# A change to a kernel

A Trainium2 kernel in raw Bass. Each change is traced through the code before it is run; then its result is given, and at the end why.

## The inputs

The reference program's inputs, by name, type and shape:

~~~text
x: float32 [6250, 64]
src: int32 [206250]
dst: int32 [206250]
edge_type_8: int32 [206250]
edge_weight: float32 [206250]
L0_gnn_conv_W: float32 [4, 64, 64]
L0_gnn_conv_b: float32 [4, 64]
L0_gnn_att_W: float32 [4, 1, 128]
L0_gnn_conv_nw: float32 [4, 64]
L0_gnn_conv_nb: float32 [4, 64]
L0_gnn_hid_W: float32 [4, 64, 64]
L0_gnn_hid_b: float32 [4, 64]
L0_gnn_hid_nw: float32 [4, 64]
L0_gnn_hid_nb: float32 [4, 64]
L1_gnn_head_w: float32 [64]
L1_gnn_head_b: float32 [1]
L1_gnn_tail_w: float32 [64]
L1_gnn_tail_b: float32 [1]
L1_gnn_rel_w: float32 [8]
L2_gnn_W1_root: float32 [64, 64]
L2_gnn_W1_rel: float32 [64, 64]
L2_gnn_b1: float32 [64]
L2_gnn_W2_root: float32 [64, 64]
L2_gnn_W2_rel: float32 [64, 64]
L2_gnn_b2: float32 [64]
~~~

## The kernel

This version passes the check below. Parts that the changes do not touch are left out, as marked.

~~~python
from contextlib import ExitStack
import concourse.bass as bass
from concourse import mybir
F32 = mybir.dt.float32
BF16 = mybir.dt.bfloat16
U8 = mybir.dt.uint8
FP8 = mybir.dt.float8e4
I32 = mybir.dt.int32
U16 = mybir.dt.uint16
ALU = mybir.AluOpType
ACT = mybir.ActivationFunctionType
AX = mybir.AxisListType.X
P = 128
N = 6250
F = 64
E = 206250
NB = -(-N // P)
NP = NB * P
LAST = N - (NB - 1) * P
TT = -(-E // P)
TF = 1620
EP = P * TF
LAYERS = 4
NTYPES = 8
CH = 27
NCH = TF // CH
OR = 4
PB = 9
NBK = CH // PB
TC = 108
LO = 112
H1 = 7
H2 = 8
HI = H1 * H2
BELOW = -2.0 ** 126
WIN = P
KC = 64
NCHUNK = TT * P // KC
NREC = EP // KC
KCOL = -(-NREC // P)
# ... lines 41 to 52 stand in the diff
FMAX = 3.4028234e38
ONE_FP8 = 56.0
# ... lines 55 to 61 left out
ALL = [(0, NB)]
PARTS = [(0, 12), (12, 24), (24, 36), (36, NB)]
# ... lines 64 to 70 stand in the diff
        def sb(name, shape, dt=F32):
            return ctx.enter_context(nc.sbuf_tensor(name, shape, dt))
        def sem(name):
            return ctx.enter_context(nc.semaphore(name))
        def dram(name, shape, dt=F32):
            return nc.dram_tensor(name, shape, dt, kind="Internal").ap()
# ... lines 77 to 84 left out
        rowptr_d = dram("rowptr_d", (LO * HI + 16,))
        x_d = dram("x_d", (NP, F))
        rel_d = dram("rel_d", (P, TF))
        lo_d = dram("lo_d", (EP,), U8)
        hi_d = dram("hi_d", (EP,), U8)
# ... lines 90 to 96 stand in the diff
        V = sb("V", [P, NB, F])
        arena = space[:, 0:19360]
        flats = space[:, 19360:22600].rearrange("p (a t) -> p a t", a=2)
        cont = space[:, 22600:24220]
        reset = space[:, 24220:25840]
        U = space[:, 25840:34988]
        xT = space[:, 34988:41276]
        ident = sb("ident", [P, P])
        iota_row = sb("iota_row", [P, WIN])
# ... lines 106 to 111 left out
        table = sb("table", [P, 3, HI], BF16)
# ... lines 113 to 143 left out
        slot_rel = sb("slot_rel", [P, NRB])
        slot_rec = sb("slot_rec", [P, NRB], I32)
        slot_base = sb("slot_base", [1, NRB], I32)
# ... lines 147 to 151 left out
        VF = V[:, :, :].rearrange("p j f -> p (j f)")
# ... lines 153 to 156 left out
        def view(at, n, dt=F32):
            v = arena[:, at:at + n]
            return v if dt == F32 else v.bitcast(dt)
        at = 0
# ... lines 161 to 164 left out
        at = 4 * TF
# ... lines 166 to 171 left out
        dig = [xT[0:TC, i * (TF // TC) * P:(i + 1) * (TF // TC) * P] for i in range(3)]
        recs = view(3456, NRB * KC)
        lo_row = view(8192, NRB * KC // 2, BF16)
        hi_row = view(10560, NRB * KC // 2, BF16)
        wrow = view(12928, NRB * KC)
# ... lines 177 to 197 stand in the diff
        place = view(at, 4 * P).rearrange("p (h w) -> p h w", h=4); at += 4 * P
        rowsum = view(at, 2 * F).rearrange("p (h f) -> p h f", h=2); at += 2 * F
        pieces = space[:, at:at + 3 * NB * F // 2].bitcast(BF16).rearrange("p (k x) -> p k x", k=3); at += 3 * NB * F // 2
        left = arena[:, 0:NB * F]
        assert at <= 23148
        dstrows = xT[:, 0:NB * P].bitcast(I32)
        def share(at, n, dt=F32):
# ... lines 205 to 216 left out
        at = 1920 + KCOL * NRB // 2
# ... lines 218 to 221 left out
        every = share(at, P // 2, BF16); at += P // 2
        present = share(at, NRB // 2, BF16); at += NRB // 2
        onesc = share(at, NRB); at += NRB
        run = share(at, 4 * NRB).rearrange("p (s b) -> p s b", s=4); at += 4 * NRB
        assert at <= 3840
# ... lines 227 to 233 stand in the diff
        thirds = [psum[:, i, 0:3 * F].rearrange("p (k f) -> p f k", k=3) for i in range(2)]
        memz = sem("memz"); padz = sem("padz"); padded = sem("padded"); loaded = sem("loaded")
# ... lines 236 to 260 left out
        square_me = sem("square_me"); squared = sem("squared"); next_ready = sem("next_ready"); next_loaded = sem("next_loaded"); half_ready = sem("half_ready"); counted = sem("counted"); pe_ok = sem("pe_ok"); sp_ok = sem("sp_ok"); digits_ready = sem("digits_ready")
# ... lines 262 to 265 left out
        key_present = sem("key_present"); run_psum = sem("run_psum"); slot_ready = sem("slot_ready"); slot_psum = sem("slot_psum")
        rec_ready = sem("rec_ready"); rec_rows = sem("rec_rows"); lo_rows = sem("lo_rows"); hi_rows = sem("hi_rows")
# ... lines 268 to 278 stand in the diff
        place_ready = sem("place_ready"); placed = sem("placed"); merged = sem("merged")
        NXG = -(-NB // 4)
# ... lines 281 to 283 left out
        block = ctx.enter_context(nc.Block())
# ... lines 285 to 288 left out
        def _(sp):
            sp.wait_ge(padz, 2)
            for k, (pad, full) in enumerate(pads):
                sp.dma_start(pad[0:E].rearrange("(a b) -> a b", a=125), full.rearrange("(a b) -> a b", a=125)).then_inc(padded, 16)
# ... lines 293 to 374 left out
            def pick_loads(k):
# ... lines 376 to 381 left out
                with sp.Fori(1, NCH // OR) as i:
                    for h in range(OR):
                        sp.wait_ge(pick_psum, i * OR + (k * NCH - (OR - 1 - h)))
                        sp.sem_inc(sp_ok, 1)
                        sp.dma_start(ohr[:, h, :], onehots[bass.ds(i * OR + h, 1)].rearrange("a p e -> (a p) e")).then_inc(oh_loaded[h], 16)
            def heads_in(n):
                sp.wait_ge(heads_done, ENDS_PER * (n + 1))
                sp.dma_start(zF, heads_d.rearrange("(p t) a -> p (t a)", t=TF)).then_inc(heads_loaded, 16)
            def scan_out(n, tile):
                sp.wait_ge(scan_ready, n + 1)
                sp.dma_start(scans_d.rearrange("(p t) a -> p (t a)", t=TF), tile).then_inc(scan_stored, 16)
            for k in range(LAYERS):
# ... lines 394 to 396 left out
                if k == 0:
                    sp.wait_ge(slot_ready, 1)
                    with nc.allow_non_contiguous_dma(reason="columns of halves of blocks"):
                        for table, halves in ((slot_rec, half_rec), (slot_dst, half_dst)):
# ... lines 401 to 409 stand in the diff
            sp.dma_start(V[0:LAST, NB - 1, :], tail).then_inc(x_back, 16)
# ... lines 411 to 416 left out
            with nc.allow_non_contiguous_dma(reason="columns of halves of blocks"):
# ... lines 418 to 434 stand in the diff
                    sp.dma_start(adj8[:, h, :], adj_d[h]).then_inc(adj_loaded[h], 16)
                with sp.Fori(1, NRB // 2) as i:
                    for h in range(2):
                        sp.wait_ge(cast_act, i * 2 + (n * NRB - 1 + h))
                        sp.wait_ge(cast_dve, i * 2 + (n * NRB - 1 + h))
                        sp.sem_inc(sp_ok, 1)
                        sp.dma_start(adj8[:, h, :], adj_d[bass.ds(i * 2 + h, 1)].rearrange("b p x -> (b p) x")).then_inc(adj_loaded[h], 16)
# ... lines 442 to 453 stand in the diff
            sp.dma_start(tail, X[0:LAST, NB - 1, :]).then_inc(out_stored, 16)
            sp.wait_ge(out_stored, 32)
        @block.gpsimd
        def _(pool):
            nc.gpsimd.iota(iota_row[:, :], pattern=[[1, WIN]], base=0, channel_multiplier=0,
# ... lines 459 to 486 left out
            def gather_chunks(out, table, each):
                for b in range(NRB):
                    nc.gpsimd.indirect_dma_start(out=out[:, b * each:(b + 1) * each], out_offset=None, in_=table,
                                                 in_offset=bass.IndirectOffsetOnAxis(ap=half_rec[:, b:b + 1], axis=0)).then_inc(
                                                     rec_rows if table is rec_d else weight_rows[b // 8], 16)
            for k in range(LAYERS):
# ... lines 493 to 498 left out
                if k == 1:
                    gather_chunks(wrow, ew_pad.rearrange("(c e) -> c e", e=KC), KC)
            scatter_heads(LAYERS)
            pool.wait_ge(wt_psum, NWT)
            pool.wait_ge(scan_stored, 16 * (LAYERS + 1))
# ... lines 504 to 509 stand in the diff
            act.wait_ge(memz, 3)
            for c in range(TF // TC):
                act.wait_ge(low_psum, c + 1)
                nc.scalar.copy(srcR[:, c * P:(c + 1) * P], tb[c % 2][0:TC, 0:P]).then_inc(low_copied, 1)
            for g in range(4):
                act.wait_ge(bb_psum, g + 1)
                nc.scalar.copy(base_bc[:, g * (TT // 4):(g + 1) * (TT // 4)], pb[g][:, 0:TT // 4]).then_inc(bb_copied, 1)
# ... lines 517 to 537 left out
            for k in range(LAYERS):
# ... lines 539 to 541 left out
                if k == 1:
                    act.wait_ge(rec_rows, 16 * NRB)
                    nc.scalar.copy(lo_row.rearrange("p (b e) -> p b e", e=KC), rec_lo).then_inc(lo_rows, 1)
                    for g in range(CODES):
                        n = min(8, NDB - 8 * (g // 2)) * P
                        at = (g // 2) * 8 * P
                        act.wait_ge(code_psum, g + 1)
                        nc.scalar.copy((loT if g % 2 == 0 else hiT)[:, at:at + n], pb[g % 4].bitcast(BF16)[:, 0:n]).then_inc(code_read, 1)
# ... lines 550 to 552 left out
            root(ALL)
# ... lines 554 to 594 stand in the diff
            def block_step(n, q, r, before, load=True):
                if before >= 2 or n:
                    act.wait_ge(applied, q * 4 + (n * NRB + r - 1))
                if load:
                    act.wait_ge(adj_loaded[r % 2], q * 32 + 16 * (n * (NRB // 2) + r // 2 + 1))
                    nc.scalar.copy(adjb[:, r % 2, 0:HALF], adj8[:, r % 2, 0:HALF]).then_inc(cast_act, 1)
            for n in range(2):
                if n == 0:
                    for h in range(2):
                        act.wait_ge(adj_stored[h], 16 * NDB)
# ... lines 605 to 617 left out
        def _(pe):
            pe.wait_ge(identz, 2)
            pe.wait_ge(loaded, 16 * NLOAD)
            for l in range(LAYERS):
                mm = nc.tensor.matmul(pb[4][0:F + 1, 2 * l:2 * l + 2], convw[:, l, :], attw[:, l, :], start=True, stop=True)
            for l in range(LAYERS):
                mm = nc.tensor.transpose(pb[5][0:F + 1, l * F:(l + 1) * F], hidw[:, l, :], ident[0:F, 0:F])
            for l in range(2):
                mm = nc.tensor.transpose(pb[5][0:F + 1, (LAYERS + l) * F:(LAYERS + l + 1) * F], rootw[:, l, :], ident[0:F, 0:F])
            for l in range(2):
                mm = nc.tensor.transpose(pb[4][0:F, 128 + l * F:128 + (l + 1) * F], relsw[:, l, :], ident[0:F, 0:F])
# ... lines 629 to 690 left out
            def products(n, weights, more=None):
                for g in range(NMG):
                    if g >= 6:
                        pe.wait_ge(mm_read, n * NMG + g - 5)
                    for j in range(8 * g, min(8 * g + 8, NB)):
                        o = pb[g % 6][:, (j - 8 * g) * F:(j - 8 * g + 1) * F]
                        mm = nc.tensor.matmul(o, xT[0:F + 1, j * P:(j + 1) * P], weights, start=True, stop=more is None)
                        if more is not None:
                            mm = nc.tensor.matmul(o, acc[0:F, j * P:(j + 1) * P], more, start=False, stop=True)
                    mm.then_inc(mm_psum, 1)
            def slots():
                pe.wait_ge(key_onehot, 1)
                for k in range(KCOL):
                    mm = nc.tensor.matmul(pb[5][:, 0:NRB], keylo[:, k, :], keyhi[:, k, :], start=(k == 0), stop=(k == KCOL - 1))
# ... lines 705 to 710 left out
            def codes():
                pe.wait_ge(lo_rows, 1)
                pe.wait_ge(hi_rows, 1)
                for g in range(CODES):
                    if g >= 4:
                        pe.wait_ge(code_read, g - 3)
                    row = lo_row if g % 2 == 0 else hi_row
                    for q in range(8 * (g // 2), min(8 * (g // 2) + 8, NDB)):
                        mm = nc.tensor.transpose(pb[g % 4].bitcast(BF16)[:, (q % 8) * P:(q % 8 + 1) * P], row[:, q * P:(q + 1) * P], ident_bf[:, :])
                    mm.then_inc(code_psum, 1)
                pe.wait_ge(code_read, CODES)
            def weights(n):
                for q in range(NWT):
# ... lines 724 to 729 left out
                    for j in range(4 * q, min(4 * q + 4, NDB)):
                        mm = nc.tensor.transpose(pb[q % 4][:, (j - 4 * q) * P:(j - 4 * q + 1) * P], wrow[:, j * P:(j + 1) * P], ident[:, :])
# ... lines 732 to 750 left out
            for n in range(3):
# ... lines 752 to 814 stand in the diff
                    pe.wait_ge(cast_dve, q * 4 + (n * NRB + r + 1))
                    if before >= 2 or n:
                        pe.wait_ge(row_ready, q * 4 + (n * NRB + r - 1))
                    for a in range(NB):
                        mm = nc.tensor.matmul(pb[r % 2][:, 0:3 * F].rearrange("p (k f) -> p k f", k=3), adjb[:, r % 2, a * P:(a + 1) * P],
                                              pieces[:, :, a * F:(a + 1) * F], start=(a == 0), stop=(a == NB - 1))
                    mm.then_inc(applied, 1)
                if before >= 1:
# ... lines 823 to 827 left out
                    nc.tensor.matmul(pb[2 + o][0:F, 0:P], rowsum[:, o % 2, :], place[:, o, :], start=True, stop=True).then_inc(placed, 1)
            def blocks(n):
# ... lines 830 to 832 left out
                with pe.Fori(1, NRB // 4) as q:
                    for r in range(4):
                        block_step(n, q, r, 4 + r)
# ... lines 836 to 842 stand in the diff
                        pe.wait_ge(at_read, n * (NB // 7) + g - 5)
                    for j in range(7):
                        mm = nc.tensor.transpose(pb[g % 6][:, j * M:(j + 1) * M], acc[0:M, (7 * g + j) * P:(7 * g + j + 1) * P],
                                                 ident[0:M, 0:M])
                    mm.then_inc(at_psum, 1)
# ... lines 848 to 860 left out
        def _(dve):
            count = [0]
# ... lines 863 to 1052 left out
            def weights(n):
                def columns_of(q):
                    return slice(4 * q * P, min(4 * q + 4, NDB) * P)
                def mask(q):
                    cols = columns_of(q)
# ... lines 1058 to 1061 left out
                    ins = nc.vector.tensor_reduce(denom_half[:, 8 * q:min(8 * q + 8, NRB)], each, AX, ALU.add)
                    if q == NWT - 1:
                        ins.then_inc(denom_ready, 1)
# ... lines 1065 to 1067 left out
                for q in range(NWT):
                    cols = columns_of(q)
                    wide = cols.stop - cols.start
# ... lines 1071 to 1073 left out
                    dve.wait_ge(wt_psum, n * NWT + q + 1)
                    nc.vector.tensor_copy(rest_of, pb[q % 4][:, 0:wide]).then_inc(wt_split, 1)
                    dve.wait_ge(wt_split, n * NWT + q + 1)
                    link(nc.vector.tensor_copy(out[:, 0, cols], rest_of))
# ... lines 1078 to 1084 stand in the diff
            def slots():
                dve.wait_ge(key_loaded, 32)
# ... lines 1087 to 1117 left out
            for k in range(LAYERS):
# ... lines 1119 to 1147 left out
                for g in range(NMG):
                    lo, hi = 8 * g, min(8 * g + 8, NB)
                    dve.wait_ge(mm_psum, k * NMG + g + 1)
                    ins = nc.vector.scalar_tensor_tensor(V[:, lo:hi, :], pb[g % 6][:, 0:(hi - lo) * F].rearrange("p (j f) -> p j f", f=F),
# ... lines 1152 to 1172 left out
            nc.vector.memset(row_a[:, :], 0.0).then_inc(scan_ready, 1)
            weights(1)
# ... lines 1175 to 1235 stand in the diff
                for g in range(NB // 7):
                    lo, hi = 7 * g, 7 * g + 7
                    dve.wait_ge(at_psum, n * (NB // 7) + g + 1)
                    p = pb[g % 6][:, 0:7 * M].rearrange("p (j f) -> p j f", f=M)
                    if scale:
                        link(nc.vector.tensor_scalar(small[:, 5, lo:hi], p[:, :, F], LEAST, None, ALU.max))
                        link(nc.vector.reciprocal(small[:, 5, lo:hi], small[:, 5, lo:hi]))
                        nc.vector.tensor_tensor(V[:, lo:hi, :], p[:, :, 0:F], bc(small[:, 5, :], lo, hi), ALU.mult).then_inc(at_read, 1)
                    else:
                        nc.vector.tensor_tensor(V[:, lo:hi, :], p, X[:, lo:hi, :], ALU.add).then_inc(at_read, 1)
# ... lines 1246 to 1250 left out
            def block_step(n, q, r, before, load=True, row=True):
# ... lines 1252 to 1265 left out
                if before >= 3:
# ... lines 1267 to 1269 left out
                    win = acc[0:F, bass.ds(first, WIN)]
# ... lines 1271 to 1290 left out
            for u in (1, 2):
# ... lines 1292 to 1294 left out
                for g in range(NMG):
# ... lines 1296 to 1298 left out
                    if u == 1:
                        nc.vector.tensor_scalar(X[:, lo:hi, :], p, 0.0, None, ALU.max).then_inc(mm_read, 1)
                    else:
                        nc.vector.scalar_tensor_tensor(V[:, lo:hi, :], p, 0.0, V[:, lo:hi, :], ALU.max, ALU.add).then_inc(mm_read, 1)
                dve.wait_ge(mm_read, (LAYERS + u) * NMG)
# ... lines 1304 to 1310 stand in the diff
            layernorm()
_INS = ['x', 'src', 'dst', 'edge_type_8', 'edge_weight', 'L0_gnn_conv_W', 'L0_gnn_conv_b', 'L0_gnn_att_W', 'L0_gnn_conv_nw',
# ... lines 1313 to 1330 left out
~~~

## The check

Each version is built for the chip and then run in the instruction-level simulator with its race detector on. The run must end, and the outputs must be finite and agree with the reference within bounds. A version can fail by a data race, a semaphore race, a deadlock, NaN or inf, wrong values, a read of memory that it has not written, or a refusal by the build. The simulator fills memory that was never written with NaN and refuses most reads of bytes that still belong to an earlier tile.

## Change 1, to the kernel above

~~~diff
--- before.py
+++ after.py
@@ -41,12 +41,11 @@
 NRB = 74
 NDB = NRB // 2
 UC = 8
-OHR = 4
-OWR = 2
 GU = KC // UC
-NUNIT = NRB * GU
+HC = 2 * UC
+HS = P // HC
+MIXED = 2 * GU - 2
 NWT = -(-NDB // 4)
-SLICE = NB // (GU - 1)
 NOROW = 100.0
 CODES = 2 * -(-NDB // 8)
 HALF = (NB // 2 + 1) * P
@@ -64,7 +63,7 @@
 FAR = 1000000
 DOWN = 2.0 ** -20
 assert LO + 2 * H2 == P and LO * HI == NP and PB * HI <= 512
-assert NRB * P == E // KC + N and SLICE * (GU - 1) == NB and TF % CH == 0 and TF % TC == 0 and NCH % OR == 0
+assert NRB * P == E // KC + N and NDB % 2 == 1 and TF % CH == 0 and TF % TC == 0 and NCH % OR == 0
 def gnn(nc, x_in, src, dst, etype, eweight, conv_W, conv_b, att_W, conv_nw, conv_nb, hid_W, hid_b, hid_nw, hid_nb,
         head_w, head_b, tail_w, tail_b, rel_w, W1_root, W1_rel, b1, W2_root, W2_rel, b2, out):
     with ExitStack() as ctx:
@@ -90,7 +89,7 @@
         d16_d = dram("d16_d", (EP,), U16)
         rec_d = dram("rec_d", (NREC, 4 * KC), U8)
         adj_d = dram("adj_d", (NRB, P, NB * P), U8)
-        w_d = dram("w_d", (P, 3 * NRB * KC), BF16)
+        cw_d = dram("cw_d", (2, NDB, P, 5 * P), BF16)
         pads = [(src_pad, src), (dst_pad, dst), (ety_pad, etype), (ew_pad, eweight)]
         space = sb("space", [P, 41276])
         X = sb("X", [P, NB, F])
@@ -177,21 +176,23 @@
         w_keep = view(3456, 3 * NRB * KC // 2, BF16).rearrange("p (k c) -> p k c", k=3)
         acc = arena[0:F + 1, 0:NP + WIN]
         at = NP + WIN
-        A = view(at, 2 * NB * P).rearrange("p (h a s) -> p h a s", h=2, s=P); at += 2 * NB * P
-        ohlo = space[:, at:at + OHR * UC * P // 2].bitcast(BF16).rearrange("p (r s a e) -> p r s a e", r=OHR, a=P, e=2); at += OHR * UC * P // 2
-        ohhi = space[:, at:at + OHR * UC * NB // 2].bitcast(BF16).rearrange("p (r s a e) -> p r s a e", r=OHR, a=NB, e=2); at += OHR * UC * NB // 2
-        ohw = space[:, at:at + OWR * 3 * UC * NB // 2].bitcast(BF16).rearrange("p (r k s a e) -> p r k s a e", r=OWR, k=3, a=NB, e=2)
-        at += OWR * 3 * UC * NB // 2
-        assert at <= 23148
+        A = space[:, at:at + 4 * NB * P].rearrange("p (h a s) -> p h a s", h=2, s=2 * P); at += 4 * NB * P
+        cw = space[:, at:at + 5 * P].bitcast(BF16).rearrange("p (h k x) -> p h k x", h=2, k=5); at += 5 * P
+        ohlo = space[:, at:at + HC * P].bitcast(BF16).rearrange("p (r s a e) -> p r s a e", r=2, a=P, e=2); at += HC * P
+        ohhi = space[:, at:at + HC * NB].bitcast(BF16).rearrange("p (r s a e) -> p r s a e", r=2, a=NB, e=2); at += HC * NB
+        ohw = space[:, at:at + 3 * HC * NB].bitcast(BF16).rearrange("p (r k s a e) -> p r k s a e", r=2, k=3, a=NB, e=2); at += 3 * HC * NB
+        adj = space[:, at:at + NP // 2].bitcast(U8).rearrange("p (h a s) -> p h a s", h=2, s=P); at += NP // 2
+        assert at <= 41276
         w_cols = space[:, 23148:30252].bitcast(BF16).rearrange("p (k c) -> p k c", k=3)
         loT = space[:, 30252:32620].bitcast(BF16)
         hiT = space[:, 32620:34988].bitcast(BF16)
-        slots2 = VF[:, 2 * P:4 * P + 2].rearrange("p (h x) -> p h x", h=2)
-        spot = VF[:, 520:520 + 2 * P].rearrange("p (h x) -> p h x", h=2)
-        denom_half = VF[:, 2176:2176 + NRB]
-        denom = VF[:, 2250:2250 + NRB]
-        digits = VF[:, 1024:1024 + P].bitcast(BF16).rearrange("p (a e) -> p a e", e=2)
-        w_left = VF[:, 1152:1152 + 1024].rearrange("p (h x) -> p h x", h=2)
+        rowT = VF[:, 0:4 * P].rearrange("p (h x) -> p h x", h=2)
+        slots2 = VF[:, 4 * P:8 * P + 4].rearrange("p (h b x) -> p h b x", h=2, b=2)
+        spot = VF[:, 8 * P + 4:12 * P + 4].rearrange("p (h b x) -> p h b x", h=2, b=2)
+        denom_half = VF[:, 2800:2800 + NRB]
+        denom = VF[:, 2874:2874 + NRB]
+        digits = VF[:, 1540:1540 + P].bitcast(BF16).rearrange("p (a e) -> p a e", e=2)
+        w_left = VF[:, 1700:1700 + 1024].rearrange("p (h x) -> p h x", h=2)
         at = NP + WIN
         adj8 = view(at, 2 * NB * P // 4, U8).rearrange("p (h x) -> p h x", h=2); at += 2 * NB * P // 4
         adjb = view(at, 2 * NB * P // 2, BF16).rearrange("p (h x) -> p h x", h=2); at += 2 * NB * P // 2
@@ -227,7 +228,6 @@
         rec8 = recs.bitcast(U8).rearrange("p (b e) -> p b e", e=4 * KC)
         rec_lo, rec_hi = rec8[:, :, 0:KC], rec8[:, :, KC:2 * KC]
         rec_dst = recs.bitcast(U16).rearrange("p (b e) -> p b e", e=2 * KC)[:, :, KC:2 * KC]
-        adj = xT[:, 0:NP // 2].bitcast(U8).rearrange("p (h a s) -> p h a s", h=2, s=P)
         psum = ctx.enter_context(nc.psum_tensor("psum", [P, 8, 512], F32))
         pb = [psum[:, i, :] for i in range(8)]
         tb = [pb[6], pb[7]]
@@ -268,11 +268,11 @@
         code_psum = sem("code_psum"); code_read = sem("code_read")
         half_moved = sem("half_moved"); weight_rows = [sem(f"weight_rows{q}") for q in range(NWT)]; wt_psum = sem("wt_psum"); wt_split = sem("wt_split")
         wt_masked = sem("wt_masked"); denom_ready = sem("denom_ready"); denom_moved = sem("denom_moved"); denom_put = sem("denom_put")
-        w_kept = sem("w_kept"); w_stored = sem("w_stored"); w_loaded = sem("w_loaded")
+        w_kept = sem("w_kept"); codes_stored = sem("codes_stored"); w_stored = sem("w_stored"); w_split = sem("w_split"); w_first = sem("w_first"); w_rest = sem("w_rest"); cw_loaded = [sem("cw_loaded0"), sem("cw_loaded1")]
         hi_made = sem("hi_made"); codes_ready = sem("codes_ready"); hot_ready = sem("hot_ready")
         adj_psum = sem("adj_psum"); adj_made = sem("adj_made"); wgt_psum = sem("wgt_psum"); wgt_made = sem("wgt_made")
-        mixed = sem("mixed"); slots_copied = sem("slots_copied")
-        spot_ready = sem("spot_ready"); spotted = sem("spotted"); summed = sem("summed")
+        mixed = sem("mixed"); rowt_ready = sem("rowt_ready"); slot_rows = sem("slot_rows"); slots_copied = sem("slots_copied")
+        spot_ready = sem("spot_ready"); spotted = sem("spotted"); summed = sem("summed"); half_summed = sem("half_summed")
         adj_stored = [sem("adj_stored0"), sem("adj_stored1")]
         ones_back = sem("ones_back"); split_ready = sem("split_ready"); adj_loaded = [sem("adj_loaded0"), sem("adj_loaded1")]
         cast_act = sem("cast_act"); cast_dve = sem("cast_dve"); applied = sem("applied"); row_ready = sem("row_ready")
@@ -401,9 +401,17 @@
                             for b in range(2):
                                 for w in range(2):
                                     sp.dma_start(halves[KC * b:KC * b + KC, w:NRB:2], table[KC * w:KC * w + KC, b:NRB:2]).then_inc(half_moved, 16)
+                if k == 1:
+                    sp.wait_ge(code_read, CODES)
+                    for n in range(2):
+                        for which, tile in ((0, loT), (1, hiT)):
+                            sp.dma_start(cw_d[n, :, :, which * P:(which + 1) * P].rearrange("d p x -> p d x"),
+                                         tile.rearrange("p (d x) -> p d x", x=P)).then_inc(codes_stored, 16)
                 if k == 2:
                     sp.wait_ge(w_kept, 1)
-                    sp.dma_start(w_d, w_keep.rearrange("p k c -> p (k c)")).then_inc(w_stored, 16)
+                    for r in range(3):
+                        sp.dma_start(cw_d[1, :, :, (2 + r) * P:(3 + r) * P].rearrange("d p x -> p d x"),
+                                     w_keep[:, r, :].rearrange("p (d x) -> p d x", x=P)).then_inc(w_stored, 16)
             whole, tail = node_dram(x_in)
             sp.wait_ge(x_ready, 2 * LAYERS + 1)
             sp.dma_start(V[:, 0:NB - 1, :], whole).then_inc(x_back, 16)
@@ -418,17 +426,47 @@
                 for b in range(2):
                     for w in range(2):
                         sp.dma_start(denom[KC * w:KC * w + KC, b:NRB:2], denom_half[KC * b:KC * b + KC, w:NRB:2]).then_inc(denom_moved, 16)
-            with sp.Fori(0, NDB) as i:
+            for q in range(NWT):
+                sp.wait_ge(w_split, q + 1)
+                lo, hi = 4 * q, min(4 * q + 4, NDB)
+                for r in range(3):
+                    sp.dma_start(cw_d[0, lo:hi, :, (2 + r) * P:(3 + r) * P].rearrange("d p x -> p d x"),
+                                 w_cols[:, r, lo * P:hi * P].rearrange("p (d x) -> p d x", x=P)).then_inc(w_rest if q else w_first, 16)
+            def codes_in(n):
+                if n == 0:
+                    sp.wait_ge(codes_stored, 64)
+                    sp.wait_ge(w_first, 48)
+                else:
+                    sp.wait_ge(w_stored, 48)
                 for h in range(2):
-                    sp.wait_ge(adj_made, i * (2 * GU) + GU * (h + 1))
+                    sp.dma_start(cw[:, h, :, :].rearrange("p k x -> p (k x)"), cw_d[n, h]).then_inc(cw_loaded[h], 16)
+            def pair(n, i, h, more=True):
+                if n == 0:
+                    for b in range(2):
+                        sp.wait_ge(adj_made, i * (4 * GU) + (2 * h + b + 1) * GU)
+                        sp.sem_inc(sp_ok, 1)
+                        at = slice(4 * i + 2 * h + b, 4 * i + 2 * h + b + 1) if isinstance(i, int) else bass.ds(i * 4 + (2 * h + b), 1)
+                        sp.dma_start(adj_d[at].rearrange("b p x -> (b p) x"), adj[:, b, :, :].rearrange("p a s -> p (a s)")).then_inc(adj_stored[b], 16)
+                if more:
+                    sp.wait_ge(hot_ready, i * (2 * HS) + (n * NDB * HS + (h + 1) * HS))
                     sp.sem_inc(sp_ok, 1)
-                    sp.dma_start(adj_d[bass.ds(i * 2 + h, 1)].rearrange("b p x -> (b p) x"),
-                                 adj[:, h, :, :].rearrange("p a s -> p (a s)")).then_inc(adj_stored[h], 16)
+                    at = slice(2 * i + h + 2, 2 * i + h + 3) if isinstance(i, int) else bass.ds(i * 2 + (h + 2), 1)
+                    sp.dma_start(cw[:, h, :, :].rearrange("p k x -> p (k x)"), cw_d[n, at].rearrange("d p x -> (d p) x")).then_inc(cw_loaded[h], 16)
+            def pairs(n):
+                with sp.Fori(0, NDB // 2 - 1) as i:
+                    for h in range(2):
+                        pair(n, i, h)
+                pair(n, NDB // 2 - 1, 0)
+                pair(n, NDB // 2 - 1, 1, more=False)
+                pair(n, NDB // 2, 0, more=False)
+            codes_in(0)
+            sp.wait_ge(w_rest, 48 * (NWT - 1))
+            pairs(0)
             def apply_loads(n):
                 for h in range(2):
                     if n == 0:
                         sp.wait_ge(adj_stored[h], 16 * NDB)
-                        sp.wait_ge(summed, NRB)
+                        sp.wait_ge(summed, NDB)
                     else:
                         sp.wait_ge(cast_act, NRB)
                         sp.wait_ge(cast_dve, NRB)
@@ -442,12 +480,12 @@
             sp.wait_ge(x_ready, 2 * LAYERS + 3)
             sp.dma_start(x_d.rearrange("(j p) f -> p j f", p=P), X[:, :, :]).then_inc(x_stored, 16)
             apply_loads(0)
-            sp.wait_ge(w_stored, 16)
-            sp.dma_start(w_cols.rearrange("p k c -> p (k c)"), w_d).then_inc(w_loaded, 16)
+            codes_in(1)
             sp.wait_ge(x_ready, 2 * LAYERS + 4)
             sp.wait_ge(x_stored, 16)
             sp.dma_start(V[:, :, :], x_d.rearrange("(j p) f -> p j f", p=P)).then_inc(x_back, 16)
             apply_loads(1)
+            pairs(1)
             sp.wait_ge(x_ready, 2 * LAYERS + 6)
             whole, tail = node_dram(out)
             sp.dma_start(whole, X[:, 0:NB - 1, :]).then_inc(out_stored, 16)
@@ -504,6 +542,7 @@
             gather_chunks(wrow, scans_d.rearrange("(c e) a -> c (e a)", e=KC), KC)
             for h in range(2):
                 pool.wait_ge(adj_stored[h], 16 * NDB)
+            pool.wait_ge(summed, NDB)
             nc.gpsimd.memset(xT[F:F + 1, :], 1.0).then_inc(ones_back, 1)
         @block.scalar
         def _(act):
@@ -554,41 +593,46 @@
             copy_xt(2 * LAYERS)
             act.wait_ge(logit_ready, LAYERS + 1)
             nc.scalar.activation(peF, peF, ACT.Exp).then_inc(exp_ready, 1)
-            def group(n, i, h, unit=True, mix=True, put=True):
-                G = i * 2 + (n * NRB + h)
-                for k in range(GU):
+            def pair(n, i, h, unit=True, mix=True, put=True):
+                D = i * 2 + (n * NDB + h)
+                fixed = isinstance(i, int)
+                for k in range(2 * GU):
+                    b, c = k // GU, (k % GU) * UC
                     if unit:
-                        u = i * (2 * GU) + (n * NUNIT + h * GU + k + 1)
+                        u = i * (4 * GU) + (n * NDB * 2 * GU + h * 2 * GU + k + 1)
                         if n == 0:
-                            if k == 0 and not (isinstance(i, int) and i == 0):
-                                act.wait_ge(adj_stored[h], i * 16)
+                            if k % GU == 0 and not (fixed and i == 0 and h == 0):
+                                act.wait_ge(adj_stored[b], i * 32 + 16 * h)
                             act.wait_ge(adj_psum, u)
-                            nc.scalar.copy(adj[:, h, :, :].rearrange("p a (w s) -> p w a s", w=2)[:, :, :, k * UC:(k + 1) * UC],
+                            nc.scalar.copy(adj[:, b, :, :].rearrange("p a (w s) -> p w a s", w=2)[:, :, :, c:c + UC],
                                            psum[:, 0:2, 0:UC * NB].rearrange("p w (s a) -> p w a s", a=NB)).then_inc(adj_made, 1)
                         act.wait_ge(wgt_psum, u)
-                        if k == 0 and mix:
-                            act.wait_ge(mixed, G - 1) if n or not isinstance(i, int) or 2 * i + h > 1 else None
-                        nc.scalar.copy(A[:, h, :, :].rearrange("p a (w s) -> p w a s", w=2)[:, :, :, k * UC:(k + 1) * UC],
+                        if k == 0 and (n or not fixed or 2 * i + h > 1):
+                            act.wait_ge(mixed, D - 1)
+                        nc.scalar.copy(A[:, h, :, b * P:(b + 1) * P].rearrange("p a (w s) -> p w a s", w=2)[:, :, :, c:c + UC],
                                        psum[:, 2 + 2 * (k % 2):4 + 2 * (k % 2), 0:UC * NB].rearrange("p w (s a) -> p w a s", a=NB)).then_inc(wgt_made, 1)
-                    if k == GU - 2 and mix:
-                        if n or not isinstance(i, int) or 2 * i + h > 2:
-                            act.wait_ge(spotted, G - 2)
+                    if put and k == 0:
+                        act.wait_ge(slot_rows, D - 1)
                         if n == 0:
-                            block = bass.ds(i * 2 + (h - 1), 1) if not isinstance(i, int) else slice(2 * i + h - 1, 2 * i + h)
-                            nc.scalar.copy(slots2[:, 1 - h, F:F + 1], denom[:, block]).then_inc(denom_put, 1)
-                        act.wait_ge(mixed, G)
-                        nc.scalar.copy(slots2[:, 1 - h, 0:F], pb[6][:, 0:F]).then_inc(slots_copied, 1)
+                            two = slice(4 * i + 2 * h - 4, 4 * i + 2 * h - 2) if fixed else bass.ds(i * 4 + (2 * h - 4), 2)
+                            nc.scalar.copy(slots2[:, h, :, P], denom[:, two]).then_inc(denom_put, 1)
+                        nc.scalar.copy(slots2[:, h, :, 0:P], pb[7][:, 0:2 * P].rearrange("p (b x) -> p b x", b=2)).then_inc(slots_copied, 1)
+                    if mix and k == MIXED:
+                        if n or not fixed or 2 * i + h > 1:
+                            act.wait_ge(slot_rows, D - 1)
+                        act.wait_ge(mixed, D)
+                        nc.scalar.copy(rowT[:, 1 - h, :], pb[6][:, 0:2 * P]).then_inc(rowt_ready, 1)
             def weighted_sum(n):
-                group(n, 0, 0, mix=False, put=False)
-                group(n, 0, 1, put=False)
-                if n == 0:
+                pair(n, 0, 0, mix=False, put=False)
+                pair(n, 0, 1, put=False)
+                with act.Fori(1, NDB // 2) as i:
                     for h in range(2):
-                        group(n, 1, h)
-                with act.Fori(2 - n, NDB) as i:
-                    for h in range(2):
-                        group(n, i, h)
-                group(n, NDB, 0, unit=False)
-                group(n, NDB, 1, unit=False, mix=False)
+                        pair(n, i, h)
+                pair(n, NDB // 2, 0)
+                pair(n, NDB // 2, 1, unit=False)
+                pair(n, NDB // 2 + 1, 0, unit=False, mix=False)
+            act.wait_ge(w_first, 48)
+            act.wait_ge(w_rest, 48 * (NWT - 1))
             act.wait_ge(denom_moved, 64)
             weighted_sum(0)
             root(ALL)
@@ -752,63 +796,75 @@
                 carries(2 * LAYERS + n, back=int(n == 2))
             weights(1)
             def products_of_unit(n, i, h, k):
-                u = i * (2 * GU) + (n * NUNIT + h * GU + k + 1)
-                early = not n and isinstance(i, int) and i == 0 and h == 0
+                u = i * (4 * GU) + (n * NDB * 2 * GU + h * 2 * GU + k + 1)
+                hot = i * (2 * HS) + (n * NDB * HS + h * HS + k // 2 + 1)
+                early = k if isinstance(i, int) and n + i + h == 0 else 2
+                ring = (k // 2) % 2
                 if n == 0:
-                    pe.wait_ge(codes_ready, u)
-                    if not early or k >= 1:
+                    if k % 2 == 0:
+                        pe.wait_ge(codes_ready, hot)
+                    if early >= 1:
                         pe.wait_ge(adj_made, u - 1)
                     for c in range(UC):
+                        col = (k % 2) * UC + c
                         for w in range(2):
                             lo, hi = KC * w, KC * w + KC
-                            mm = nc.tensor.matmul(psum[:, w, c * NB:(c + 1) * NB], ohlo[lo:hi, k % OHR, c // 2, :, c % 2],
-                                                  ohhi[lo:hi, k % OHR, c // 2, :, c % 2], start=True, stop=True)
+                            mm = nc.tensor.matmul(psum[:, w, c * NB:(c + 1) * NB], ohlo[lo:hi, ring, col // 2, :, col % 2],
+                                                  ohhi[lo:hi, ring, col // 2, :, col % 2], start=True, stop=True)
                     mm.then_inc(adj_psum, 1)
-                pe.wait_ge(hot_ready, u)
-                if not early or k >= 2:
+                if k % 2 == 0:
+                    pe.wait_ge(hot_ready, hot)
+                if early >= 2:
                     pe.wait_ge(wgt_made, u - 2)
                 for c in range(UC):
+                    col = (k % 2) * UC + c
                     for r in range(3):
                         for w in range(2):
                             lo, hi = KC * w, KC * w + KC
-                            mm = nc.tensor.matmul(psum[:, 2 + 2 * (k % 2) + w, c * NB:(c + 1) * NB], ohlo[lo:hi, k % OHR, c // 2, :, c % 2],
-                                                  ohw[lo:hi, k % OWR, r, c // 2, :, c % 2], start=(r == 0), stop=(r == 2))
+                            mm = nc.tensor.matmul(psum[:, 2 + 2 * (k % 2) + w, c * NB:(c + 1) * NB], ohlo[lo:hi, ring, col // 2, :, col % 2],
+                                                  ohw[lo:hi, ring, r, col // 2, :, col % 2], start=(r == 0), stop=(r == 2))
                 mm.then_inc(wgt_psum, 1)
-            def group(n, i, h, unit=True, mix=True, put=True):
-                G = i * 2 + (n * NRB + h)
-                local = 2 * i + h if isinstance(i, int) else 99
-                M = F + 1 if n == 0 else F
-                for k in range(GU):
+            def pair(n, i, h, unit=True, mix=True, put=True):
+                D = i * 2 + (n * NDB + h)
+                for k in range(2 * GU):
                     if unit:
                         products_of_unit(n, i, h, k)
-                    if put and k == 0:
+                    if put and k == 2:
                         if n == 0:
-                            pe.wait_ge(denom_put, G - 1)
-                        pe.wait_ge(slots_copied, G - 1)
-                        pe.wait_ge(spot_ready, G - 1)
-                        if n or local > 2:
-                            pe.wait_ge(summed, G - 2)
-                        nc.tensor.matmul(pb[7][0:M, 256:256 + P], slots2[:, h, 0:M], spot[:, h, :], start=True, stop=True).then_inc(spotted, 1)
-                    if mix and k < GU - 1:
+                            pe.wait_ge(denom_put, D - 1)
+                        pe.wait_ge(slots_copied, D - 1)
+                        pe.wait_ge(spot_ready, D - 1)
+                        for b in range(2):
+                            there = pb[7][:, (2 + b) * P:(3 + b) * P]
+                            if n == 0:
+                                nc.tensor.matmul(there[F:F + 1, :], slots2[:, h, b, P:P + 1], spot[:, h, b, :], start=True, stop=True)
+                            nc.tensor.matmul(there[0:F, :], slots2[:, h, b, F:P], spot[:, h, b, :], start=True, stop=False)
+                            mm = nc.tensor.matmul(there[0:F, :], slots2[:, h, b, 0:F], spot[:, h, b, :], start=False, stop=True)
+                        mm.then_inc(spotted, 1)
+                    if mix and k < MIXED:
                         if k == 0:
-                            pe.wait_ge(wgt_made, i * (2 * GU) + (n * NUNIT + h * GU))
-                            if n or local > 1:
-                                pe.wait_ge(slots_copied, G - 1)
-                        for a in range(k * SLICE, (k + 1) * SLICE):
-                            mm = nc.tensor.matmul(pb[6][:, 0:F], A[:, 1 - h, a, :], X[:, a, :], start=(a == 0), stop=(a == NB - 1))
-                        if k == GU - 2:
+                            pe.wait_ge(wgt_made, i * (4 * GU) + (n * NDB * 2 * GU + h * 2 * GU))
+                            if n or not isinstance(i, int) or 2 * i + h > 1:
+                                pe.wait_ge(rowt_ready, D - 1)
+                        for a in range(NB * k // MIXED, NB * (k + 1) // MIXED):
+                            half = F * (a % 2)
+                            mm = nc.tensor.matmul(pb[6][half:half + F, 0:2 * P], X[:, a, :], A[:, 1 - h, a, :], start=(a < 2), stop=(a >= NB - 2))
+                        if k == MIXED - 1:
                             mm.then_inc(mixed, 1)
+                    if mix and k == MIXED + 1:
+                        pe.wait_ge(rowt_ready, D)
+                        for b in range(2):
+                            mm = nc.tensor.transpose(pb[7][:, b * P:(b + 1) * P], rowT[:, 1 - h, b * P:(b + 1) * P], ident[:, :])
+                        mm.then_inc(slot_rows, 1)
             def weighted_sum(n):
-                group(n, 0, 0, mix=False, put=False)
-                group(n, 0, 1, put=False)
-                if n == 0:
+                pair(n, 0, 0, mix=False, put=False)
+                pair(n, 0, 1, put=False)
+                with pe.Fori(1, NDB // 2) as i:
                     for h in range(2):
-                        group(n, 1, h)
-                with pe.Fori(2 - n, NDB) as i:
-                    for h in range(2):
-                        group(n, i, h)
-                group(n, NDB, 0, unit=False)
-                group(n, NDB, 1, unit=False, mix=False)
+                        pair(n, i, h)
+                pair(n, NDB // 2, 0)
+                pair(n, NDB // 2, 1, unit=False)
+                pair(n, NDB // 2 + 1, 0, unit=False, mix=False)
             def block_step(n, q, r, before, load=True):
                 if load:
                     pe.wait_ge(cast_act, q * 4 + (n * NRB + r + 1))
@@ -836,7 +892,7 @@
                 for r in range(3):
                     block_step(n, NRB // 4, r, 5, load=r < 2)
             def acc_rows(n):
-                pe.wait_ge(summed, (n + 1) * NRB)
+                pe.wait_ge(summed, (n + 1) * NDB)
                 M = F + 1 if n == 0 else F
                 for g in range(NB // 7):
                     if g >= 6:
@@ -1078,7 +1134,10 @@
                     link(nc.vector.tensor_tensor(rest_of, rest_of, out[:, 0, cols], ALU.subtract))
                     link(nc.vector.tensor_copy(out[:, 1, cols], rest_of))
                     ins = nc.vector.tensor_tensor(out[:, 2, cols], rest_of, out[:, 1, cols], ALU.subtract)
-                    if n == 0 and q == NWT - 1:
+                    if n:
+                        ins.then_inc(w_split, 1)
+                        dve.wait_ge(w_split, q + 1)
+                    elif q == NWT - 1:
                         ins.then_inc(w_kept, 1)
                     else:
                         link(ins)
@@ -1175,61 +1234,61 @@
             def twice(n):
                 link(nc.vector.tensor_copy(digits, iota_bf[:, :].unsqueeze(2).to_broadcast([P, P, 2])))
                 link(nc.vector.memset(acc, 0.0))
-            def onehots_of_unit(n, i, h, k):
-                done = i * (2 * GU) + (n * NUNIT + h * GU + k)
-                local = 16 * i + h * GU + k if isinstance(i, int) else 99
-                col = bass.ds(i * P + (h * KC + k * UC), UC)
-                def codes(t, wide):
-                    return t.rearrange("p (s e) -> p s e", e=2).unsqueeze(2).to_broadcast([P, UC // 2, wide, 2])
+            def onehots_of_step(n, i, h, t):
+                done = i * (2 * HS) + (n * NDB * HS + h * HS + t)
+                ring, cols = t % 2, slice(t * HC, (t + 1) * HC)
+                def pairs_of(v, wide):
+                    return v.rearrange("p (s e) -> p s e", e=2).unsqueeze(2).to_broadcast([P, UC, wide, 2])
                 def table(wide):
-                    return digits[:, 0:wide, :].unsqueeze(1).to_broadcast([P, UC // 2, wide, 2])
-                if n or local >= OHR:
-                    dve.wait_ge(wgt_psum, done - (OHR - 1))
-                nc.vector.tensor_tensor(ohhi[:, k % OHR, :, :, :], codes(hiT[:, col], NB), table(NB), ALU.is_equal).then_inc(hi_made, 1)
-                nc.vector.tensor_tensor(ohlo[:, k % OHR, :, :, :], codes(loT[:, col], P), table(P), ALU.is_equal).then_inc(codes_ready, 1)
+                    return digits[:, 0:wide, :].unsqueeze(1).to_broadcast([P, UC, wide, 2])
+                if t == 0:
+                    dve.wait_ge(cw_loaded[h], i * 16 + 16 * (n * (NDB // 2 + 1 - h) + 1))
+                if not (isinstance(i, int) and n + i + h == 0 and t < 2):
+                    dve.wait_ge(wgt_psum, i * (4 * GU) + 2 * (n * NDB * HS + h * HS + t - 1))
+                nc.vector.tensor_tensor(ohhi[:, ring, :, :, :], pairs_of(cw[:, h, 1, cols], NB), table(NB), ALU.is_equal).then_inc(hi_made, 1)
+                nc.vector.tensor_tensor(ohlo[:, ring, :, :, :], pairs_of(cw[:, h, 0, cols], P), table(P), ALU.is_equal).then_inc(codes_ready, 1)
                 dve.wait_ge(hi_made, done + 1)
-                if n or local >= OWR:
-                    dve.wait_ge(wgt_psum, done - (OWR - 1))
                 for r in range(3):
-                    ins = nc.vector.tensor_tensor(ohw[:, k % OWR, r, :, :, :], ohhi[:, k % OHR, :, :, :], codes(w_cols[:, r, col], NB), ALU.mult)
+                    ins = nc.vector.tensor_tensor(ohw[:, ring, r, :, :, :], ohhi[:, ring, :, :, :], pairs_of(cw[:, h, 2 + r, cols], NB), ALU.mult)
                 ins.then_inc(hot_ready, 1)
-            def group(n, i, h, bases, unit=True, mix=True, put=True):
-                G = i * 2 + (n * NRB + h)
-                local = 2 * i + h if isinstance(i, int) else 99
-                M = F + 1 if n == 0 else F
-                for k in range(GU):
+            def pair(n, i, h, bases, unit=True, mix=True, put=True):
+                D = i * 2 + (n * NDB + h)
+                for t in range(HS):
                     if unit:
-                        onehots_of_unit(n, i, h, k)
-                    if put and k == 2:
-                        dve.wait_ge(spotted, G - 1)
-                        if n or local > 2:
-                            dve.wait_ge(summed, G - 2)
-                        win = acc[0:M, bass.ds(bases[h], P)]
-                        nc.vector.tensor_tensor(win, pb[7][0:M, 256:256 + P], win, ALU.add).then_inc(summed, 1)
-                    if mix and k == 4:
-                        if n or local > 2:
-                            dve.wait_ge(spotted, G - 2)
-                        block = bass.ds(i * 2 + (h - 1), 1) if not isinstance(i, int) else slice(2 * i + h - 1, 2 * i + h)
-                        nc.vector.tensor_scalar(spot[:, 1 - h, :], iota_row[:, :], slot_rel[:, block], None, ALU.is_equal).then_inc(spot_ready, 1)
-            def bases_of(i):
-                return nc.values_load_multi_w_load_instructions(slot_base[0:1, bass.ds(i * 2 - 2, 2)], engines=[mybir.EngineType.DVE],
+                        onehots_of_step(n, i, h, t)
+                    if put and t == 2:
+                        dve.wait_ge(spotted, D - 1)
+                        M = F + 1 if n == 0 else F
+                        for b in range(2):
+                            win = acc[0:M, bass.ds(bases[2 * h + b], P)]
+                            ins = nc.vector.tensor_tensor(win, pb[7][0:M, (2 + b) * P:(3 + b) * P], win, ALU.add)
+                            if b == 0:
+                                ins.then_inc(half_summed, 1)
+                                dve.wait_ge(half_summed, D - 1)
+                            else:
+                                ins.then_inc(summed, 1)
+                    if mix and t == 5:
+                        for b in range(2):
+                            block = bass.ds(i * 4 + (2 * h - 2 + b), 1) if not isinstance(i, int) else slice(4 * i + 2 * h - 2 + b, 4 * i + 2 * h - 1 + b)
+                            ins = nc.vector.tensor_scalar(spot[:, 1 - h, b, :], iota_row[:, :], slot_rel[:, block], None, ALU.is_equal)
+                        ins.then_inc(spot_ready, 1)
+            def bases_of(i, count=4):
+                return nc.values_load_multi_w_load_instructions(slot_base[0:1, bass.ds(i * 4 - 4, count)], engines=[mybir.EngineType.DVE],
                                                                 min_val=0, max_val=N - 1)[1]
             def weighted_sum(n):
                 twice(n)
-                group(n, 0, 0, None, mix=False, put=False)
-                group(n, 0, 1, None, put=False)
-                if n == 0:
-                    bases = bases_of(1)
-                    for h in range(2):
-                        group(n, 1, h, bases)
-                with dve.Fori(2 - n, NDB) as i:
+                pair(n, 0, 0, None, mix=False, put=False)
+                pair(n, 0, 1, None, put=False)
+                with dve.Fori(1, NDB // 2) as i:
                     bases = bases_of(i)
                     for h in range(2):
-                        group(n, i, h, bases)
-                bases = bases_of(NDB)
-                group(n, NDB, 0, bases, unit=False)
-                group(n, NDB, 1, bases, unit=False, mix=False)
-                dve.wait_ge(summed, (n + 1) * NRB)
+                        pair(n, i, h, bases)
+                bases = bases_of(NDB // 2)
+                pair(n, NDB // 2, 0, bases)
+                pair(n, NDB // 2, 1, bases, unit=False)
+                bases = bases_of(NDB // 2 + 1, 2)
+                pair(n, NDB // 2 + 1, 0, bases, unit=False, mix=False)
+                dve.wait_ge(summed, (n + 1) * NDB)
             weighted_sum(0)
             def from_acc(n, scale):
                 M = F + 1 if scale else F
@@ -1304,7 +1363,6 @@
                 if u == 1:
                     nc.vector.memset(row_a[:, :], 0.0).then_inc(x_ready, 1)
             layernorm()
-            dve.wait_ge(w_loaded, 16)
             dve.wait_ge(x_ready, 2 * LAYERS + 5)
             weighted_sum(1)
             from_acc(1, False)
~~~

### Trace

1. Hunks in order.
- Constants: HC=16, HS=8, MIXED=14; the SLICE assert goes.
- DRAM: `w_d` becomes `cw_d` (2, 37, 128, 640) bf16.
- Views: A, cw, ohlo, ohhi, ohw and adj are laid from 6400 into space; rowT, slots2, spot, digits, w_left and denom move within VF.
- Semaphores: codes_stored, w_split, w_first, w_rest, cw_loaded, rowt_ready, slot_rows and half_summed are new.
- SP: stores of codes and weights, `codes_in`, `pair`, `pairs`; summed counts become NDB.
- Pool: waits summed before the memset of the ones row.
- ACT, PE, DVE: groups of one block become pairs of blocks. Bank 6 holds the mix, bank 7 the transposes and the spot products.
- DVE: w_split is added and the w_loaded wait leaves.

2. Space in fp32 words: 6400 + 25088 = 31488 (A); +640 = 32128 (cw); +2048 = 34176 (ohlo); +784 = 34960 (ohhi); +2352 = 37312 (ohw); +3136 = 40448 (adj). The limit 41276 holds, with 3312 bytes spare, and the tensor itself does not grow. In VF, rowT is 0..512, slots2 512..1028, spot 1028..1540, digits 1540..1668, w_left 1700..2724, denom_half 2800..2874 and denom 2874..2948. These are disjoint and below 3136.

3. Does anything live under the wider views? A covers w_cols and the start of loT, whose stores to `cw_d` read them. ACT waits `w_first` 48 and `w_rest` 432. Its A writes follow wgt_psum, hence hot_ready, hence cw_loaded, and SP loads only after `codes_stored` 64. ohlo and ohhi lie in loT/hiT and follow the same chain. ohw and adj lie in xT, and Pool now waits `summed, NDB` before row F is refilled. In sum 1, cw sits inside the old loT, which the passing code kept intact until that sum, so `codes_in(1)` can load it early.

4. Is each `cw_d` byte written before its load? Sum 0, d=0 and 1 need q=0 (d 0..3): w_first 48 is three full DMAs. The rest wait w_rest 48*9. Sum 1 waits w_stored 48, and codes_stored was passed earlier. Loads on h=0 number 1+17+1 = 19 (d=0..36 even), on h=1 1+17 = 18. DVE waits `16 * (n * (NDB // 2 + 1 - h) + 1)` plus 16i, so offsets 19 and 18 match. Reuse waits hot_ready through pair D, so one load per slot is in flight.

5. adj stores: SP waits 32i + 8(2h+b+1) and writes block 4i+2h+b. At i=18, h=0 these are blocks 72 and 73. ACT waits adj_stored[b] ≥ 32i+16h, exactly D earlier stores. Each total is 37*16, as the readers expect.

6. Counts for D = 2i+h+37n. mixed and slot_rows reach D at D=1..37. spotted, summed, half_summed and slots_copied reach D-1 at D=2..38. In sum 1 D starts at 37, the first mix gives 38 and the last put gives 74. Bases: i=1 reads 0..3, i=18 reads 68..71, `bases_of(19, 2)` reads 72 and 73.

7. Can the pair stall? PE k=13 finishes the mix. ACT copies unit 14, then waits mixed D, then writes rowT. PE k=15 needs adj_made for unit 14 and wgt_made for unit 13, both given, then rowt_ready D. ACT in D+1 copies unit 0, waits slot_rows D and fills slots2; PE at k=2 waits that. DVE t=2 waits spotted D-1, and of this pair's DVE steps PE k=2 needs only the hot step t=1. No cycle results.

8. Ring slots: step t waits wgt_psum = 2*(steps-1), so step t-2 is read in full. For sum 1, t=0, that is 590, right for the 592 units of sum 0. A[h] is rewritten after mixed D-1, which read it.

9. Bank 6: even a writes partitions 0..63, odd a 64..127, with start for a=0 and a=1 and stop for a=47 and a=48. The Trainium skill's page on PSUM says first_mm clears only the quadrants written, so the open halves do not disturb each other. Bank 7: the two products into 0..63 are adjacent, the F row is in another quadrant, and the transposes need no accumulation.

10. Values: rowT holds even sums below and odd sums above; after the transpose columns 0:F and F:P are both multiplied by spot and summed. Mix D handles pair D-1 and put D handles D-2: denom at 4i+2h-4, bases at 4i-4+2h+b, spot[1-h] written at D for put D+1. All agree.

11. The DVE wait on summed G-2 went. Could b=0 of D read an acc window that b=1 of D-1 still writes? b=1 at t=2 precedes t=3's codes_ready on the in-order Vector queue; PE waits it before spotted D-1, which DVE waits. In the tail, spot_ready 37 follows summed 36 and is waited by PE before spotted 37. Inside a pair half_summed orders the windows.

12. The PE wait on summed went too. In the loop, k≥6 waits codes_ready of t=3, issued after the bank 7 reads. In tail pair D=37 there are no units: PE issues spot 36 and the rest of the mix, then transposes into bank 7 columns 0..255, while DVE reads columns 256..511. No semaphore orders these; the addresses are disjoint. About 42 fp32 matmuls of 256 columns and an ACT copy lie between, against two short reads, so simultaneous access is unlikely. The next spot write waits spot_ready 37, so the bytes are safe. This is a bank-level residue.

13. w_stored now gets three increments of 16. The printed SP wait became 48. Any wait on it in left-out lines would keep its old value; none is printed, so this stays a risk only. The page on DMA warns that a shared semaphore reaches a partial count before all data lands.

14. Operands: the adj and A copies keep four dims, M=1 at partition 64 is a legal start, and outputs stay within 512 columns. DMA innermost runs are contiguous.

15. Forecast: counts, ring reuse and values close. The riskiest new access is the tail transpose beside DVE's reads of bank 7, kept apart in bytes by the column split and in reuse by `pe.wait_ge(spot_ready, D - 1)`. A pass is likelier than not; a data race, from that bank or from w_stored, is the main alternative.

Verdict before the run: it passes the check (chance of passing: 66 in 100).

### Result

The version failed with a data race.

~~~text
PsumBankConflict: PSUM bank conflict (core 0): PE WRITE(psum) and the earlier DVE READ(psum) both use PSUM bank 7, partitions 0-31, and nothing orders them: the earlier instruction is DVE instruction #2824 and engine PE is only synchronized with DVE instructions through #2822.
Prior Instruction I-23372 : DVE TensorTensor out=[dt.float32@space_set:R[DVE_tmp_23375][[41276, 65], [1, 128]]] in=[dt.float32@psum_set+3968:[[4096, 65], [1, 128]], dt.float32@space_set:R[DVE_tmp_23375][[41276, 65], [1, 128]]] op=AluOpType.add  update:S[summed]++1
Current Instruction I-14990 :  PE Matmult wait:S[rowt_ready]>=37 out=[dt.float32@psum_set+3584:[[4096, 128], [1, 128]]] in=[dt.float32@ident_set:[[128, 128], [1, 128]], dt.float32@V_set:[[3136, 128], [1, 128]]] start_tensor_calc=True stop_tensor_calc=True is_transpose=True tile_size=(128, 128) tile_position=(0, 0) 
~~~

## Trying a fix

Step 12 found this: `rowt_ready` at 37 marks tail pair D = 37, offset 3584 is bank 7 column 0 of the transposes, and 3968 is column 384, DVE's read for b = 1. Disjoint columns share the bank, so PE needs `summed` at D - 1.

~~~diff
--- before.py
+++ after.py
@@ -854,4 +854,6 @@
                     if mix and k == MIXED + 1:
                         pe.wait_ge(rowt_ready, D)
+                        if put:
+                            pe.wait_ge(summed, D - 1)
                         for b in range(2):
                             mm = nc.tensor.transpose(pb[7][:, b * P:(b + 1) * P], rowT[:, 1 - h, b * P:(b + 1) * P], ident[:, :])
~~~

The put of pair D raises `summed` to D - 1 after both bank 7 reads, so the transposes follow them, in the tail and in both sums; ACT's later read follows through `slot_rows`. DVE reaches that put needing only `spotted` D - 1, issued at k = 2, so no cycle appears. The next `summed` increment follows a later `spotted`. What remains is a hidden second fault, such as a left-out wait on `w_stored`. Chance of passing: 80 in 100.

The patched version passed the check.

The run confirms that `pe.wait_ge(summed, D - 1)` before the transposes removes the conflict and adds no deadlock; the patched version was not run on a chip. This cures the fault and gives up only the overlap of DVE's adds with the transposes in the tail. The forecast's "needing only `spotted` D - 1" is false: with units, DVE also waits `cw_loaded`, `wgt_psum` and `hi_made` before that put.

## Why change 1 failed

The deciding rule is the check's, and the Trainium skill's PSUM page has it too: conflict is per bank and quadrant, whatever the columns. Before the change bank 7 held only the spot products here, and PE waited `summed` at G - 2 before writing the next. An overlap on a chip would raise `PSUM_COLLISION` and could corrupt the read. Whether it would occur is unclear: 42 mix matmuls and an ACT copy intervene (not run).

The trace in hindsight. Step 12 found the exact pair and wrote "No semaphore orders these; the addresses are disjoint", then let likely timing close it as "a bank-level residue". `pe.wait_ge(rowt_ready, D)` leads only to ACT's copy and PE's own mix, with no link to the DVE adds of D=37. That settled the verdict before the run.

Step 15 then credited `pe.wait_ge(spot_ready, D - 1)`, which does guard the reuse of the spot columns but does not order the transposes after the reads. At D=37 that wait asks for 36, set in D=36 before the two adds; asking for 37, at D=38, it comes after the transposes. Steps 11 and 12 also rest on `codes_ready`, which PE waits only when `n == 0`; in sum 1 the `hot_ready` wait does that work. Step 3 puts `ohw` wholly in `xT`, but by step 2's sums it starts at word 34960, so its first 28 words lie in `hiT`, which ends at 34988; the `codes_stored` chain covers those words too.

The `w_stored` lines of step 13, ranked as an alternative in step 15, are unchanged in the patched version, and the check did not object: the one printed wait asks for the full 48 of the three stores.

To carry over. When a change puts a second PE output into a PSUM bank that another engine reads or writes, look for a semaphore path between the two in every call, and above all in the peeled tail calls, where `unit=False` drops waits. Disjoint columns or a long gap in time do not order accesses to one bank and quadrant.
